# A change to a kernel

A Trainium2 kernel in Tile for eight cores. Each change is traced through the code before it is run; then its result is given, and at the end why.

## The inputs

From the reference program:

~~~python
kernel_name = 'mk_prb_d1_jaxref_r8_f12407'
~~~

The reference program's inputs, by name, type and shape, before any split over the cores:

~~~text
L0_attn_x: bfloat16 [16, 256, 128]
L0_attn_a_log: bfloat16 [128, 16]
L0_attn_b: bfloat16 [128, 16]
L0_attn_c: bfloat16 [128, 16]
L0_attn_dt_w: bfloat16 [128, 128]
L0_attn_dt_b: bfloat16 [128]
L0_attn_conv_w: bfloat16 [128, 1, 3]
L0_attn_conv_b: bfloat16 [128]
L0_ffn_ln_g: bfloat16 [128]
L0_ffn_ln_b: bfloat16 [128]
L0_ffn_Wq: bfloat16 [128, 1024]
L0_ffn_Wk: bfloat16 [128, 1024]
L0_ffn_Wv: bfloat16 [128, 1024]
L0_ffn_q_scale: bfloat16 [16, 1, 64]
L0_ffn_k_scale: bfloat16 [16, 1, 64]
L0_ffn_Wo: bfloat16 [1024, 128]
L0_ffn_gate_w: bfloat16 [128, 8]
L0_ffn_gate_b: bfloat16 [8]
L0_ffn_w1: bfloat16 [8, 128, 512]
L0_ffn_b1: bfloat16 [8, 512]
L0_ffn_w2: bfloat16 [8, 512, 128]
L0_ffn_b2: bfloat16 [8, 128]
~~~

## The kernel

This version passes the check below.

~~~python
import contextlib
import concourse.bass as bass
import concourse.tile as tile
from concourse import mybir
F32 = mybir.dt.float32
BF16 = mybir.dt.bfloat16
ACT = mybir.ActivationFunctionType
ALU = mybir.AluOpType
AX = mybir.AxisListType
NB = 4
HP = 8
NE = 8
FK = 4
DS = 16
LIMIT = 60.0
def input_shard_spec():
    return {"L0_attn_x": (("core_a", "core_b", "hbm"), None, None)}
def kernel(tc, ins, outs):
    nc = tc.nc
    out = outs[0]
    x = ins["L0_attn_x"]
    P = 128
    with (
        tc.sbuf_pool(name="const", bufs=1) as cp,
        tc.sbuf_pool(name="work", bufs=2) as wp,
        tc.psum_pool(name="psM", bufs=2) as psM,
        tc.psum_pool(name="psX", bufs=1) as psX,
        tc.psum_pool(name="psY", bufs=1) as psY,
        contextlib.ExitStack() as wide,
    ):
        psS = wide.enter_context(tc.psum_pool(name="psS", bufs=2))
        def ct(name, shape, dt=BF16):
            return cp.tile(shape, dt, name=name)
        def pm(name, shape, dt=F32):
            return psM.tile(shape, dt, name=name, tag="mm")
        def px(name, shape, dt=F32):
            return psX.tile(shape, dt, name=name, tag="x")
        def after(later, *earlier):
            for e in earlier:
                tc.add_manual_dep(later.ins, e.ins.name, mybir.DependencyInfo(
                    mybir.DependencyClass.NoSync, mybir.DependencyReason.DATA), reason="order on one engine")
        nc.scalar.preload_act_table_set("abs_reciprocal_sqrt_and_small")
        x_sb = ct("x_sb", [P, NB, P])
        nc.sync.dma_start(out=x_sb[:], in_=x.rearrange("b (h p) d -> p (b h) d", p=P))
        wq = ct("wq", [P, 1024])
        wk = ct("wk", [P, 1024])
        wv = ct("wv", [P, 1024])
        cols = ct("cols", [P, 4])
        nc.scalar.dma_start(out=cols[:, 0:1], in_=ins["L0_ffn_ln_g"][:].unsqueeze(1))
        nc.sync.dma_start(out=cols[:, 1:2], in_=ins["L0_ffn_ln_b"][:].unsqueeze(1))
        nc.scalar.dma_start(out=wq[:], in_=ins["L0_ffn_Wq"][:, :])
        nc.scalar.dma_start(out=wk[:], in_=ins["L0_ffn_Wk"][:, :])
        cw = ct("cw", [P, 3])
        nc.sync.dma_start(out=cw[:], in_=ins["L0_attn_conv_w"].rearrange("c o k -> c (o k)"))
        dtw = ct("dtw", [P, P])
        nc.sync.dma_start(out=dtw[:], in_=ins["L0_attn_dt_w"][:, :])
        qk8 = ct("qk8", [HP, 2, P])
        nc.sync.dma_start(out=qk8[:, 0, :], in_=ins["L0_ffn_q_scale"].rearrange("(k h) o d -> k (h o d)", h=2))
        nc.sync.dma_start(out=qk8[:, 1, :], in_=ins["L0_ffn_k_scale"].rearrange("(k h) o d -> k (h o d)", h=2))
        nc.sync.dma_start(out=wv[:], in_=ins["L0_ffn_Wv"][:, :])
        nc.sync.dma_start(out=cols[:, 3:4], in_=ins["L0_attn_conv_b"][:].unsqueeze(1))
        nc.sync.dma_start(out=cols[:, 2:3], in_=ins["L0_attn_dt_b"][:].unsqueeze(1))
        abc = ct("abc", [P, 3, DS])
        for i, n in enumerate(["L0_attn_a_log", "L0_attn_b", "L0_attn_c"]):
            nc.sync.dma_start(out=abc[:, i, :], in_=ins[n][:, :])
        ident = ct("ident", [P, P])
        nc.gpsimd.memset(ident[:], 0.0)
        nc.gpsimd.affine_select(out=ident[:], in_=ident[:], compare_op=ALU.not_equal, fill=1.0, base=0,
                                pattern=[[-1, P]], channel_multiplier=1)
        wz = ct("wz", [P, 512])
        nc.vector.memset(wz[:], 0.0)
        wps = px("wps", [P, 512])
        for i in range(11):
            nc.tensor.matmul(out=wps[:], lhsT=wz[:, 0:P], rhs=wz[:], start=True, stop=True)
        eps = ct("eps", [P, 3], F32)
        nc.vector.memset(eps[:, 0:1], 1e-5)
        nc.vector.memset(eps[:, 1:2], 1e-10)
        nc.vector.memset(eps[:, 2:3], 1e-12)
        xnT = ct("xnT", [P, 2, 258])
        nc.gpsimd.memset(xnT[:, :, 0:258:257], 0.0)
        blk = ct("blk", [P, 64])
        nc.gpsimd.memset(blk[:], 0.0)
        for half in range(2):
            nc.gpsimd.memset(blk[64 * half:64 * half + 64, 32 + half:33 + half], 1.0)
        def stats(src, mv, js, tag):
            for j in js:
                st = wp.tile([P, 6], F32, name="st" + tag, bufs=4)
                nc.vector.bn_stats(out=st[:], in_=src[:, j, :])
                nc.vector.bn_aggr(out=mv[:, j, :], in_=st[:])
        def rsqrt(dst, src, scale, bias):
            return (nc.scalar.activation(out=dst, in_=src, func=ACT.Ln, scale=scale, bias=bias),
                    nc.scalar.activation(out=dst, in_=dst, func=ACT.Exp, scale=-0.5))
        mv = ct("mv", [P, NB, 2], F32)
        stats(x_sb, mv, range(NB), "a")
        r2 = ct("r2", [P, NB], F32)
        r2_done = nc.scalar.activation(out=r2[:], in_=mv[:, :, 1], func=ACT.Abs_reciprocal_sqrt, scale=1.0 + 1e-5, bias=eps[:, 1:2])
        r1 = ct("r1", [P, NB], F32)
        r1_done = nc.scalar.activation(out=r1[:], in_=mv[:, :, 1], func=ACT.Abs_reciprocal_sqrt, bias=eps[:, 0:1])
        after(r1_done, r2_done)
        after(nc.scalar.preload_act_table_set("natural_log_exp_and_others"), r1_done)
        gbf = ct("gbf", [P, 4], F32)
        nc.scalar.copy(out=gbf[:, 0:2], in_=cols[:, 0:2])
        hn = ct("hn", [P, NB, P])
        xn = ct("xn", [P, NB, P])
        hT = ct("hT", [P, NB * P])
        tp = pm("tp", [P, NB, P], BF16)
        for j in range(NB):
            nc.vector.tensor_scalar(out=hn[:, j, :], in0=x_sb[:, j, :], scalar1=mv[:, j, 0:1], scalar2=r2[:, j:j + 1],
                                    op0=ALU.subtract, op1=ALU.mult)
            tr = nc.tensor.transpose(tp[:, j, :], hn[:, j, :], ident[:])
        for j in range(4):
            after(nc.tensor.matmul(out=wps[:], lhsT=wz[:, 0:P], rhs=wz[:], start=True, stop=True), tr)
        rbc = ct("rbc", [P, HP, 2, 512])
        GR = ((0, 1, 2, 3), (4, 5, 6, 7))
        raw = ct("raw", [P, HP, 2, 512])
        va = ct("va", [P, NB, 16, 65])
        pqs, sqs, sss, pvs = {}, {}, {}, {}
        last_rbc = [None]
        def project(hp):
            pq = pqs[hp] = psS.tile([P, 2, 512], F32, name="S", tag="S")
            for qk, w in enumerate((wq, wk)):
                nc.tensor.matmul(out=pq[:, qk, :], lhsT=w[:, hp * P:(hp + 1) * P], rhs=hT[:], start=True, stop=True)
        def keep(hp):
            if hp == 5:
                nc.vector.tensor_copy(out=raw[:, hp], in_=pqs[hp][:])
            else:
                nc.scalar.copy(out=raw[:, hp], in_=pqs[hp][:])
        def square(hp):
            sq = sqs[hp] = wp.tile([P, 2, 512], BF16, name="sq", bufs=4)
            if hp in (4, 6):
                for qk in range(2):
                    nc.gpsimd.tensor_tensor(out=sq[:, qk, :], in0=raw[:, hp, qk, :], in1=raw[:, hp, qk, :], op=ALU.mult)
            else:
                nc.vector.tensor_tensor(out=sq[:], in0=raw[:, hp], in1=raw[:, hp], op=ALU.mult)
        def sums(g, hps):
            if g not in sss:
                sss[g] = px("ss", [P, 512])
            for hp in hps:
                for qk in range(2):
                    c = 32 * (2 * (hp % 2) + qk)
                    m = 32 - 2 * (hp // 2)
                    nc.tensor.matmul(out=sss[g][c:c + 32, :], lhsT=blk[:, m:m + 32], rhs=sqs[hp][:, qk, :],
                                     start=(hp < GR[g][0] + 2), stop=(hp >= GR[g][-1] - 1), tile_position=(0, c))
        def norms(g):
            rl = wp.tile([P, 512], F32, name="rl")
            rn = wp.tile([P, 512], BF16, name="rn")
            nc.scalar.activation(out=rl[:], in_=sss[g][:], func=ACT.Ln, bias=eps[:, 2:3])
            nc.scalar.activation(out=rn[:], in_=rl[:], func=ACT.Exp, scale=-0.5)
            for hp in GR[g]:
                for qk in range(2):
                    r0 = 32 * (2 * (hp % 2) + qk) + 2 * (hp // 2)
                    last_rbc[0] = nc.sync.dma_start(out=rbc[:, hp, qk, :], in_=rn[r0:r0 + 2, :].unsqueeze(1).broadcast_to([2, 64, 512]))
        def values(k, half):
            pv = pvs[k, half] = pm("pv", [P, 512]) if k >= 2 and (k, half) != (2, 1) else psY.tile([P, 512], F32, name="pv", tag="y")
            nc.tensor.matmul(out=pv[:], lhsT=hT[:, k * P:(k + 1) * P], rhs=wv[:, half * 512:(half + 1) * 512], start=True, stop=True)
        def keep_values(k, half, act):
            src = pvs[k, half][:].rearrange("p (h d) -> p h d", d=64)
            dst = va[:, k, 8 * half:8 * half + 8, 0:64]
            if act:
                nc.scalar.copy(out=dst, in_=src)
            else:
                nc.vector.tensor_copy(out=dst, in_=src)
        qT = raw[:, :, 0, :]
        kT = raw[:, :, 1, :]
        def normed(hp, k=True):
            nc.vector.scalar_tensor_tensor(out=qT[:, hp, :], in0=qT[:, hp, :], scalar=ccol[:, hp:hp + 1],
                                           in1=rbc[:, hp, 0, :], op0=ALU.mult, op1=ALU.mult)
            if k:
                nc.vector.tensor_tensor(out=kT[:, hp, :], in0=kT[:, hp, :], in1=rbc[:, hp, 1, :], op=ALU.mult)
        def logits(u):
            hp, b = divmod(u, 2)
            S = Ss[u] = psS.tile([P, 2, 512], F32, name="S", tag="S")
            t0 = b * 256
            for c, k, w in ((0, 0, 256), (256, 128, 128)):
                for h in range(2):
                    s = slice(64 * h, 64 * h + 64)
                    nc.tensor.matmul(out=S[:, h, c:c + w], lhsT=kT[s, hp, t0 + k:t0 + k + 128],
                                     rhs=qT[s, hp, t0 + k:t0 + k + w], start=True, stop=True)
        Ss = {}
        c8 = ct("c8", [HP, P])
        cm = ct("cm", [HP, 1])
        cmx = ct("cmx", [1, 1], F32)
        flag = ct("flag", [1, 1], mybir.dt.int32)
        ccol = ct("ccol", [P, HP], F32)
        cwf = ct("cwf", [P, 3], F32)
        dcw = ct("dcw", [P, 3, P])
        xf = ct("xf", [P, 512])
        dwT = ct("dwT", [P, P])
        dt_ = ct("dt_", [P, 512], F32)
        u = ct("u", [P, 512], F32)
        sp = ct("sp", [P, DS], F32)
        spm = ct("spm", [P, DS], F32)
        wbc = ct("wbc", [P, DS], F32)
        dg = ct("dg", [P, DS, P])
        def dgs(a, b):
            for d in range(a, b):
                nc.gpsimd.tensor_scalar(out=dg[:, d, :], in0=ident[:], scalar1=wbc[:, d:d + 1], scalar2=None, op0=ALU.mult)
        ET = mybir.EngineType
        order = contextlib.ExitStack()
        order.enter_context(tc.manual_schedule(engines={ET.PE, ET.Activation, ET.DVE, ET.Pool}))
        nc.vector.tensor_scalar(out=hT[:], in0=tp[:].rearrange("p k c -> p (k c)"), scalar1=gbf[:, 0:1], scalar2=gbf[:, 1:2],
                                op0=ALU.mult, op1=ALU.add)
        nc.gpsimd.memset(va[:, :, :, 64:65], 1.0)
        nc.gpsimd.tensor_copy(out=cwf[:], in_=cw[:])
        for k in range(2):
            nc.gpsimd.tensor_scalar(out=dcw[:, k, :], in0=ident[:], scalar1=cwf[:, k:k + 1], scalar2=None, op0=ALU.mult)
        for j in range(NB):
            nc.gpsimd.tensor_scalar(out=xn[:, j, :], in0=x_sb[:, j, :], scalar1=mv[:, j, 0:1], scalar2=r1[:, j:j + 1],
                                    op0=ALU.subtract, op1=ALU.mult)
        for k in range(2, 3):
            nc.gpsimd.tensor_scalar(out=dcw[:, k, :], in0=ident[:], scalar1=cwf[:, k:k + 1], scalar2=None, op0=ALU.mult)
        nc.gpsimd.tensor_copy(out=gbf[:, 2:4], in_=cols[:, 2:4])
        nc.gpsimd.tensor_tensor(out=wbc[:], in0=abc[:, 1, :], in1=abc[:, 2, :], op=ALU.mult)
        nc.gpsimd.tensor_scalar(out=spm[:], in0=abc[:, 0, :], scalar1=0.0, scalar2=None, op0=ALU.max)
        dwp = pm("dwp", [P, P], BF16)
        nc.tensor.transpose(dwp[:], dtw[:], ident[:])
        project(0)
        nc.vector.tensor_copy(out=dwT[:], in_=dwp[:])
        project(1)
        nc.vector.scalar_tensor_tensor(out=c8[:], in0=qk8[:, 0, :], scalar=10.0, in1=qk8[:, 1, :], op0=ALU.mult, op1=ALU.mult)
        nc.vector.tensor_reduce(out=cm[:], in_=c8[:], axis=AX.X, op=ALU.max, apply_absolute_value=True)
        cps = pm("cps", [P, HP], BF16)
        nc.tensor.transpose(cps[:], c8[:], ident[0:HP, 0:HP])
        nc.vector.tensor_copy(out=ccol[:], in_=cps[:])
        keep(0)
        square(0)
        project(2)
        keep(1)
        tp2 = pm("tp2", [P, NB, P], BF16)
        for j in range(NB):
            nc.tensor.transpose(tp2[:, j, :], xn[:, j, :], ident[:])
        nc.vector.scalar_tensor_tensor(out=sp[:], in0=abc[:, 0, :], scalar=-1.0, in1=abc[:, 0, :], op0=ALU.mult, op1=ALU.min)
        square(1)
        nc.vector.tensor_copy(out=xnT[:, :, 1:257], in_=tp2[:].rearrange("p (b n) c -> p b (n c)", b=2))
        keep(2)
        project(3)
        values(0, 0)
        keep(3)
        square(2)
        keep_values(0, 0, False)
        xc = pm("xc", [P, 2, 256])
        for k in range(3):
            nc.tensor.matmul(out=xc[:], lhsT=dcw[:, k, :], rhs=xnT[:, :, k:k + 256], start=(k == 0), stop=(k == 2))
        project(4)
        values(0, 1)
        sums(0, (0, 1))
        nc.scalar.activation(out=xf[:], in_=xc[:].rearrange("p b t -> p (b t)"), func=ACT.Identity, bias=gbf[:, 3:4])
        square(3)
        keep(4)
        zp = pm("zp", [P, 512])
        nc.tensor.matmul(out=zp[:], lhsT=dwT[:], rhs=xf[:], start=True, stop=True)
        sums(0, (2, 3))
        project(5)
        keep_values(0, 1, False)
        nc.vector.tensor_scalar(out=dt_[:], in0=zp[:], scalar1=gbf[:, 2:3], scalar2=-40.0, op0=ALU.add, op1=ALU.max)
        norms(0)
        keep(5)
        dgs(0, 6)
        square(4)
        project(6)
        square(5)
        keep(6)
        project(7)
        values(1, 0)
        nc.scalar.activation(out=dt_[:], in_=dt_[:], func=ACT.Exp, scale=-1.0)
        keep(7)
        sums(1, (4, 5))
        square(6)
        keep_values(1, 0, False)
        nc.scalar.activation(out=dt_[:], in_=dt_[:], func=ACT.Ln, bias=1.0)
        nc.scalar.activation(out=sp[:], in_=sp[:], func=ACT.Exp)
        values(1, 1)
        square(7)
        sums(1, (6, 7))
        nc.scalar.activation(out=dt_[:], in_=dt_[:], func=ACT.Exp, scale=-1.0)
        nc.scalar.activation(out=sp[:], in_=sp[:], func=ACT.Ln, bias=1.0)
        keep_values(1, 1, True)
        normed(0)
        norms(1)
        nc.gpsimd.tensor_scalar(out=dt_[:], in0=dt_[:], scalar1=0.1 - 0.001, scalar2=0.001, op0=ALU.mult, op1=ALU.add)
        nc.gpsimd.tensor_tensor(out=sp[:], in0=sp[:], in1=spm[:], op=ALU.add)
        nc.gpsimd.tensor_scalar(out=sp[:], in0=sp[:], scalar1=1e-30, scalar2=-1.0, op0=ALU.max, op1=ALU.mult)
        nc.gpsimd.tensor_tensor(out=u[:], in0=dt_[:], in1=xf[:], op=ALU.mult)
        nc.gpsimd.memset(dt_[:].rearrange("p (b t) -> p b t", b=2)[:, :, 0:1], 1e34)
        logits(0)
        def late(*a, **k):
            after(nc.sync.dma_start(*a, **k), last_rbc[0])
        x_pj = ct("x_pj", [P, NB, P])
        late(out=x_pj[:], in_=x.rearrange("b (q j) d -> (b q) j d", j=NB))
        lnb_bc = ct("lnb_bc", [P, P])
        late(out=lnb_bc[:], in_=ins["L0_ffn_ln_b"][:].unsqueeze(0).broadcast_to([P, P]))
        wo = ct("wo", [P, HP, P])
        late(out=wo[:], in_=ins["L0_ffn_Wo"].rearrange("(k p) d -> p k d", p=P))
        gw = ct("gw", [P, NE])
        late(out=gw[:], in_=ins["L0_ffn_gate_w"][:, :])
        gb = ct("gb", [P, NE])
        late(out=gb[:], in_=ins["L0_ffn_gate_b"][:].unsqueeze(0).broadcast_to([P, NE]))
        b1t = ct("b1t", [NE, 512])
        late(out=b1t[:], in_=ins["L0_ffn_b1"][:, :])
        b2t = ct("b2t", [NE, P])
        late(out=b2t[:], in_=ins["L0_ffn_b2"][:, :])
        w1 = ct("w1", [P, NE, 512])
        w2 = ct("w2", [P, NE, FK, P])
        for e in range(0, NE, 4):
            late(out=w1[:, e:e + 4, :], in_=ins["L0_ffn_w1"][e:e + 4].rearrange("e d f -> d e f"))
            late(out=w2[:, e:e + 4], in_=ins["L0_ffn_w2"][e:e + 4].rearrange("e (p k) d -> p e k d", k=FK))
        lng_bc = ct("lng_bc", [P, P])
        late(out=lng_bc[:], in_=ins["L0_ffn_ln_g"][:].unsqueeze(0).broadcast_to([P, P]))
        o_sb = ct("o_sb", [P, NB, 1024])
        oT = ct("oT", [P, HP, 512])
        dA = ct("dA", [P, DS, 512], F32)
        def probs(u):
            pT = pTs[u] = wp.tile([P, 2, 384], BF16, name="pT", bufs=6)
            nc.scalar.activation(out=pT[:], in_=Ss.pop(u)[:, :, 0:384], func=ACT.Exp)
        def causal(u):
            v = pTs[u][:].rearrange("p h (n c) -> p h n c", c=128)[:, :, 0:3:2, :]
            nc.gpsimd.affine_select(out=v, in_=v, compare_op=ALU.is_ge, fill=0.0, base=0,
                                    pattern=[[0, 2], [0, 2], [1, 128]], channel_multiplier=-1)
        def heads_out(u):
            hp, b = divmod(u, 2)
            pT = pTs.pop(u)
            av = avs[u] = pm("av", [P, 2, 2, 65])
            for h in range(2):
                hh = 2 * hp + h
                nc.tensor.matmul(out=av[:, 0, h, :], lhsT=pT[:, h, 0:128], rhs=va[:, 2 * b, hh, :], start=True, stop=True)
                nc.tensor.matmul(out=av[:, 1, h, :], lhsT=pT[:, h, 128:256], rhs=va[:, 2 * b, hh, :], start=True, stop=False)
                nc.tensor.matmul(out=av[:, 1, h, :], lhsT=pT[:, h, 256:384], rhs=va[:, 2 * b + 1, hh, :], start=False, stop=True)
        def heads_den(u):
            rc = wp.tile([P, 2, 2, 1], F32, name="rc", bufs=3)
            nc.vector.reciprocal(out=rc[:], in_=avs[u][:, :, :, 64:65])
            return rc
        def heads_norm(u, rc):
            hp, b = divmod(u, 2)
            av = avs.pop(u)
            ov = o_sb[:, 2 * b:2 * b + 2, hp * P:(hp + 1) * P].rearrange("p n (h d) -> p n h d", h=2)
            nc.vector.tensor_tensor(out=ov, in0=av[:, :, :, 0:64], in1=rc[:].broadcast_to([P, 2, 2, 64]), op=ALU.mult)
        def flip(hp, alone=False):
            to = tos[hp] = pm("to2", [P, 4, P], BF16) if alone else psY.tile([P, 4, P], BF16, name="to", tag="y")
            for k in range(NB):
                nc.tensor.transpose(to[:, k, :], o_sb[:, k, hp * P:(hp + 1) * P], ident[:])
        def keep_flip(hp):
            src = tos.pop(hp)[:].rearrange("p k c -> p (k c)")
            if hp in ON_ACT:
                nc.scalar.copy(out=oT[:, hp, :], in_=src)
            else:
                nc.vector.tensor_copy(out=oT[:, hp, :], in_=src)
        pTs, avs, tos, s_ds = {}, {}, {}, {}
        wop = [px("wop", [P, 2, P]), None]
        def wo_acc(hp, half):
            if wop[half] is None:
                wop[half] = psS.tile([P, 2, 512], F32, name="S", tag="S")[:, 0, 0:2 * P].rearrange("p (j c) -> p j c", j=2)
            for j in range(2):
                nc.tensor.matmul(out=wop[half][:, j, :], lhsT=oT[:, hp, 2 * half + j:512:NB], rhs=wo[:, hp, :],
                                 start=(hp == 0 and j == 0), stop=(hp == HP - 1), skip_group_check=True)
        def hum(n):
            for _ in range(n):
                nc.tensor.matmul(out=wop[0][:], lhsT=wz[:, 0:P], rhs=wz[:, 0:2 * P], start=False, stop=False, skip_group_check=True)
        def decay(d):
            nc.scalar.activation(out=dA[:, d, :], in_=dt_[:], func=ACT.Exp, scale=sp[:, d:d + 1])
        def scan(d, part=None):
            t = slice(0, 512) if part is None else slice(256 * part, 256 * part + 256)
            if not part:
                s_ds[d] = wp.tile([P, 512], BF16, name="s_d", bufs=13)
            nc.vector.tensor_tensor_scan(out=s_ds[d][:, t], data0=dA[:, d, t], data1=u[:, t], initial=0.0, op0=ALU.mult, op1=ALU.add)
        def collect(d, js=range(NB)):
            for j in js:
                nc.tensor.matmul(out=yacc[:, j, :], lhsT=s_ds[d][:, j:512:NB], rhs=dg[:, d, :], start=False,
                                 stop=(d == DS - 1), skip_group_check=True)
        def warm(n):
            wps = psS.tile([P, 2, 512], F32, name="S", tag="S")
            for _ in range(n):
                nc.tensor.matmul(out=wps[:, 0, :], lhsT=wz[:, 0:P], rhs=wz[:], start=True, stop=True)
        b1c = ct("b1c", [P, FK, NE], F32)
        mv2 = ct("mv2", [P, NB, 2], F32)
        r3 = ct("r3", [P, NB], F32)
        mr = ct("mr", [P, NB, 1], F32)
        h2n = [ct(f"h2n{j}", [P, P]) for j in range(NB)]
        h2T = ct("h2T", [P, 512])
        NU = 2 * HP
        LAG = 3
        ON_ACT = (3, 5)
        WARM = {14: 1, 15: 1, 16: 1, 18: 1}
        NORMED = {1: 4, 5: 5, 7: 6, 11: 7}
        KEEP = {6: 0, 8: 1, 10: 2, 12: 3, 14: 4, 16: 5, 18: 6, 19: 7}
        WO = {7: 0, 9: 1, 11: 2, 13: 3, 15: 4, 17: 5}
        KNORM = {1: 4, 3: 5, 5: 6, 7: 7}
        SCANS = {4: (0,), 8: (1,), 12: (2,)}
        NSA = sum(len(v) for v in SCANS.values())
        DECAYS = {1: (0,), 2: (1,), 4: (2,), 6: (3,), 8: (4,), 9: (5,), 11: (6,), 12: (7,), 14: (8,), 16: (9, 10), 17: (11, 12, 13), 18: (14, 15)}
        for hp in (2, 3):
            nc.gpsimd.tensor_tensor(out=kT[:, hp, :], in0=kT[:, hp, :], in1=rbc[:, hp, 1, :], op=ALU.mult)
        normed(1)
        for s in range(NU + LAG + 1):
            if 0 <= s - LAG < NU - 1:
                heads_out(s - LAG)
            if s == NU + 1:
                heads_out(NU - 1)
            if s + 1 < NU:
                logits(s + 1)
            if s < 2:
                values(2, s)
                values(3, s)
            if s < NU:
                probs(s)
                causal(s)
                if s in KNORM:
                    hp = KNORM[s]
                    nc.gpsimd.tensor_tensor(out=kT[:, hp, :], in0=kT[:, hp, :], in1=rbc[:, hp, 1, :], op=ALU.mult)
            if KEEP.get(s) in ON_ACT:
                keep_flip(KEEP[s])
            if s < 2:
                keep_values(2, s, True)
                keep_values(3, s, False)
                normed(2 + s, False)
            for d in DECAYS.get(s, ()):
                decay(d)
            if 0 <= s - LAG < NU:
                rc = heads_den(s - LAG)
            if s >= LAG + 2 and (s - LAG) % 2 == 0:
                flip((s - LAG - 2) // 2, alone=s == NU + LAG)
            if s == NU + LAG:
                for half in range(2):
                    wo_acc(HP - 2, half)
            if s in KEEP and s < NU + LAG and KEEP[s] not in ON_ACT:
                keep_flip(KEEP[s])
            if 0 <= s - LAG < NU:
                heads_norm(s - LAG, rc)
            if s in NORMED:
                normed(NORMED[s], False)
            if s in WO:
                wo_acc(WO[s], 0)
            for hp in {NU: (0, 1), NU + 1: (2, 3), NU + 2: (4, 5)}.get(s, ()):
                wo_acc(hp, 1)
            if s in WARM:
                hum(WARM[s])
            for d in SCANS.get(s, ()):
                scan(d)
            if s == NU + 2:
                scan(NSA, 0)
            if s == NU + 3:
                keep_flip(HP - 1)
                scan(NSA, 1)
        b1ps = pm("b1ps", [P, FK, NE], BF16)
        for f in range(FK):
            nc.tensor.transpose(b1ps[:, f, :], b1t[:, f:512:FK], ident[0:NE, 0:NE])
        for half in range(2):
            wo_acc(HP - 1, half)
        yacc = psY.tile([P, NB, P], F32, name="yacc", tag="y")
        nc.tensor.matmul(out=yacc[:].rearrange("p k c -> p (k c)"), lhsT=ident[:],
                         rhs=x_pj[:].rearrange("p k c -> p (k c)"), start=True, stop=False, skip_group_check=True)
        nc.tensor.matmul(out=yacc[:], lhsT=ident[:], rhs=lnb_bc[:].unsqueeze(1).broadcast_to([P, NB, P]),
                         start=False, stop=False, skip_group_check=True)
        for d in range(NSA):
            collect(d)
        warm(2)
        dgs(6, DS)
        sts = [wp.tile([P, 6], F32, name="stb", bufs=4) for j in range(NB)]
        for j in range(NB + 1):
            if j < NB:
                nc.vector.bn_stats(out=sts[j][:], in_=wop[j // 2][:, j % 2, :])
            if j:
                nc.vector.bn_aggr(out=mv2[:, j - 1, :], in_=sts[j - 1][:])
        rsqrt(r3[:], mv2[:, :, 1], 1.0, eps[:, 0:1])
        scan(NSA + 1, 0)
        nc.vector.tensor_copy(out=b1c[:], in_=b1ps[:])
        nc.vector.scalar_tensor_tensor(out=mr[:], in0=mv2[:, :, 0:1], scalar=-1.0, in1=r3[:].unsqueeze(2), op0=ALU.mult, op1=ALU.mult)
        tp3 = pm("tp3", [P, NB, P], BF16)
        for j in (0, 2, 1, 3):
            if j < 2:
                nc.vector.tensor_scalar(out=h2n[j][:], in0=wop[0][:, j, :], scalar1=mv2[:, j, 0:1], scalar2=r3[:, j:j + 1],
                                        op0=ALU.subtract, op1=ALU.mult)
            else:
                nc.scalar.activation(out=h2n[j][:], in_=wop[1][:, j - 2, :], func=ACT.Identity, scale=r3[:, j:j + 1], bias=mr[:, j, :])
            nc.tensor.transpose(tp3[:, j, :], h2n[j][:], ident[:])
        scan(NSA + 1, 1)
        table = nc.scalar.preload_act_table_set("gelu_apprx_tanh_and_others")
        warm(2)
        nc.vector.tensor_scalar(out=h2T[:], in0=tp3[:].rearrange("p k c -> p (k c)"), scalar1=gbf[:, 0:1], scalar2=gbf[:, 1:2],
                                op0=ALU.mult, op1=ALU.add)
        scan(NSA + 2)
        wide.close()
        psE = wide.enter_context(tc.psum_pool(name="psE", bufs=1))
        bank = [psE.tile([P, 512], F32, name=f"bank{i}")[:] for i in range(4)]
        hid, po = {}, {}
        def up(i):
            nc.tensor.matmul(out=bank[i % 4], lhsT=w1[:, i // FK, i % FK:512:FK], rhs=h2T[:], start=True, stop=True)
        def gelu(i):
            e, f = divmod(i, FK)
            if f == 0:
                hid[e] = wp.tile([P, FK, 512], BF16, name="hid")
            nc.scalar.activation(out=hid[e][:, f, :], in_=bank[i % 4], func=ACT.Gelu_apprx_tanh, bias=b1c[:, f, e:e + 1])
        def down(i):
            e, f = divmod(i, FK)
            if f == 0:
                po[e] = pm("po", [P, NB, P])
            for j in range(NB):
                nc.tensor.matmul(out=po[e][:, j, :], lhsT=hid[e][:, f, j * P:(j + 1) * P], rhs=w2[:, e, f, :],
                                 start=(f == 0 and j == 0), stop=(f == FK - 1), skip_group_check=True)
        up(0)
        up(1)
        gp = px("gp", [P, NB, NE])
        for j in range(NB):
            nc.tensor.matmul(out=gp[:, j, :], lhsT=h2T[:, j * P:(j + 1) * P], rhs=gw[:], start=True, stop=True)
        up(2)
        collect(NSA)
        collect(NSA + 1)
        gm = ct("gm", [P, NB, 1], F32)
        gs = ct("gs", [P, NB, NE], F32)
        gden = ct("gden", [P, NB, NE], F32)
        gsb = ct("gsb", [P, NB, NE])
        gsT = ct("gsT", [NE, NB, P])
        acc = [ct(f"acc{i}", [P, NB, P], F32) for i in range(2)]
        fin = ct("fin", [P, NB, P], F32)
        G = NE * FK
        mos = {}
        scans = dict(zip((0, 2, 5, 7, 9, 13, 17, 18, 21, 25), range(NSA + 3, DS)))
        collects = dict(zip((4, 6, 9, 13, 15, 17, 19, 21, 23, 25, 26, 27), [(d, j) for d in range(NSA + 3, NSA + 6) for j in range(NB)]))
        def add_expert(e, j, dst):
            nc.vector.scalar_tensor_tensor(out=dst[:, j, :], in0=po[e][:, j, :], scalar=gs[:, j, e:e + 1],
                                           in1=acc[(e - 1) % 2][:, j, :], op0=ALU.mult, op1=ALU.add)
        for i in range(G + 1):
            if i < G:
                gelu(i)
            if i + 3 < G:
                up(i + 3)
            if i >= 1:
                down(i - 1)
            if i == 0:
                collect(NSA + 2)
                nc.vector.tensor_tensor(out=gs[:], in0=gp[:], in1=gb[:].unsqueeze(1).broadcast_to([P, NB, NE]), op=ALU.add)
                nc.vector.tensor_reduce(out=gm[:], in_=gs[:], axis=AX.X, op=ALU.max)
                nc.gpsimd.tensor_tensor(out=gs[:], in0=gs[:], in1=gm[:].broadcast_to([P, NB, NE]), op=ALU.subtract)
            if i == 1:
                nc.scalar.activation(out=gs[:], in_=gs[:], func=ACT.Tanh, scale=0.5)
                nc.gpsimd.tensor_scalar(out=gden[:], in0=gs[:], scalar1=-1.0, scalar2=1.0, op0=ALU.mult, op1=ALU.add)
                nc.gpsimd.tensor_scalar(out=gs[:], in0=gs[:], scalar1=1.0, scalar2=None, op0=ALU.add)
                nc.vector.reciprocal(out=gden[:], in_=gden[:])
                nc.gpsimd.tensor_tensor(out=gs[:], in0=gs[:], in1=gden[:], op=ALU.mult)
            if i == 3:
                nc.vector.tensor_reduce(out=gm[:], in_=gs[:], axis=AX.X, op=ALU.add)
                nc.vector.reciprocal(out=gm[:], in_=gm[:])
                nc.gpsimd.tensor_tensor(out=gs[:], in0=gs[:], in1=gm[:].broadcast_to([P, NB, NE]), op=ALU.mult)
                nc.gpsimd.tensor_copy(out=gsb[:], in_=gs[:])
            e, f = divmod(i - 1, FK)
            if f == FK - 1 and e == NE - 2:
                for j in range(NB):
                    add_expert(e, j, acc[e % 2])
            elif f == FK - 1 and 0 <= e < NE - 2:
                mo = mos[e] = wp.tile([P, NB, P], F32, name="mo", bufs=3)
                nc.vector.tensor_tensor(out=mo[:], in0=po[e][:], in1=gs[:, :, e:e + 1].broadcast_to([P, NB, P]), op=ALU.mult)
                if e == 2:
                    nc.vector.tensor_tensor(out=mo[:], in0=b2s[:], in1=mo[:], op=ALU.add)
                if e:
                    src = mos[0] if e == 1 else acc[(e - 1) % 2]
                    for js in (slice(0, 2), slice(2, 4)) if e == NE - 3 else (slice(0, 4),):
                        nc.gpsimd.tensor_tensor(out=acc[e % 2][:, js], in0=src[:, js], in1=mo[:, js], op=ALU.add)
            if i in scans:
                scan(scans[i])
            if i == 7:
                gtp = px("gtp", [NE, NB, P], BF16)
                for j in range(NB):
                    nc.tensor.transpose(gtp[:, j, :], gsb[:, j, :], ident[:])
            if i == 8:
                nc.vector.tensor_copy(out=gsT[:], in_=gtp[:])
            if i == 11:
                b2s = px("b2s", [P, NB, P])
                for j in range(NB):
                    nc.tensor.matmul(out=b2s[:, j, :], lhsT=gsT[:, j, :], rhs=b2t[:], start=True, stop=True)
            if i == 17:
                cmp_ = px("cmp_", [1, HP], BF16)
                nc.tensor.transpose(cmp_[:], cm[:], ident[0:HP, 0:HP])
            if i == 25:
                nc.vector.tensor_reduce(out=cmx[:], in_=cmp_[:], axis=AX.X, op=ALU.max)
                nc.vector.tensor_scalar(out=flag[:], in0=cmx[:], scalar1=LIMIT, scalar2=None, op0=ALU.is_gt)
            if i in collects:
                collect(collects[i][0], (collects[i][1],))
        for d in range(NSA + 6, DS):
            collect(d)
        nc.scalar.preload_act_table_set("abs_reciprocal_sqrt_and_small")
        mv3 = ct("mv3", [P, NB, 2], F32)
        r4 = ct("r4", [P, NB], F32)
        res = [ct(f"res{i}", [P, 2 * P]) for i in range(2)]
        every = [ct(f"every{i}", [P, 8, 2 * P]) for i in range(2)]
        def last_sum(fast):
            for i in range(2):
                js = (2 * i, 2 * i + 1)
                if fast and i == 0:
                    for j in js:
                        add_expert(NE - 1, j, fin)
                    for j in (2, 3):
                        nc.scalar.mul(out=fin[:, j, :], in_=po[NE - 1][:, j, :], mul=gs[:, j, NE - 1:NE])
                    nc.gpsimd.tensor_tensor(out=fin[:, 2:4], in0=fin[:, 2:4], in1=acc[(NE - 2) % 2][:, 2:4], op=ALU.add)
                sts = [wp.tile([P, 6], F32, name="stc", bufs=4) for j in js]
                for j in js:
                    nc.vector.bn_stats(out=sts[j % 2][:], in_=fin[:, j, :])
                for j in js:
                    nc.vector.bn_aggr(out=mv3[:, j, :], in_=sts[j % 2][:])
                nc.scalar.activation(out=r4[:, js[0]:js[1] + 1], in_=mv3[:, js[0]:js[1] + 1, 1], func=ACT.Abs_reciprocal_sqrt, bias=eps[:, 0:1])
                for j in js:
                    nc.vector.scalar_tensor_tensor(out=fin[:, j, :], in0=fin[:, j, :], scalar=mv3[:, j, 0:1], in1=lng_bc[:],
                                                   op0=ALU.subtract, op1=ALU.mult)
                for j in js:
                    nc.vector.scalar_tensor_tensor(out=res[i][:, (j % 2) * P:(j % 2) * P + P], in0=fin[:, j, :], scalar=r4[:, j:j + 1],
                                                   in1=yacc[:, j, :], op0=ALU.mult, op1=ALU.add)
        last_sum(True)
        order.close()
        ov = out.rearrange("(r b) (q j) d -> (b q) r j d", r=8, j=NB)
        def gather():
            with tc.collective(replica_groups=[list(range(8))], shared_outs=[e[:] for e in every], sems=2) as cc:
                for i in range(2):
                    cc.remote_dma_broadcast_einops(every[i][:], res[i][:], remote_sem=cc.sems[i], repeat="R p f -> S p R f")
                for i in range(2):
                    cc.wait_inc(cc.sems[i], 16, acquire=[every[i][:]])
            for i in range(2):
                for h in range(2):
                    nc.sync.dma_start(out=ov[:, 4 * h:4 * h + 4, 2 * i:2 * i + 2, :],
                                      in_=every[i][:].rearrange("p r (j d) -> p r j d", j=2)[:, 4 * h:4 * h + 4])
        gather()
        def again(psS):
            for hp in range(HP):
                for b in range(2):
                    t0 = b * 256
                    S = psS.tile([P, 2, 512], F32, name="S", tag="S")
                    for h in range(2):
                        s = slice(64 * h, 64 * h + 64)
                        for n in range(2):
                            w = 128 * (n + 1)
                            nc.tensor.matmul(out=S[:, h, 256 * n:256 * n + w], lhsT=qT[s, hp, t0 + 128 * n:t0 + 128 * n + 128],
                                             rhs=kT[s, hp, t0:t0 + w], start=True, stop=True)
                    lg = dA[:, 2 * b:2 * b + 2, :].rearrange("p h (n c) -> p (h n) c", n=2)
                    pr = rbc[:, b, :, :].rearrange("p h (n c) -> p (h n) c", n=2)
                    for h in range(2):
                        nc.vector.tensor_copy(out=lg[:, 2 * h, 0:128], in_=S[:, h, 0:128])
                        nc.vector.memset(lg[:, 2 * h, 128:256], -1e9)
                        nc.vector.tensor_copy(out=lg[:, 2 * h + 1, :], in_=S[:, h, 256:512])
                        for n in range(2):
                            v = lg[:, 2 * h + n, 128 * n:128 * n + 128]
                            nc.gpsimd.affine_select(out=v, in_=v, compare_op=ALU.is_ge, fill=-1e9, base=0,
                                                    pattern=[[-1, 128]], channel_multiplier=1)
                    rm = wp.tile([P, 4, 1], F32, name="rm")
                    nc.vector.tensor_reduce(out=rm[:], in_=lg, axis=AX.X, op=ALU.max)
                    nc.vector.tensor_tensor(out=lg, in0=lg, in1=rm[:].broadcast_to([P, 4, 256]), op=ALU.subtract)
                    nc.scalar.activation(out=lg, in_=lg, func=ACT.Exp)
                    nc.vector.tensor_reduce(out=rm[:], in_=lg, axis=AX.X, op=ALU.add)
                    nc.vector.reciprocal(out=rm[:], in_=rm[:])
                    nc.vector.tensor_tensor(out=pr, in0=lg, in1=rm[:].broadcast_to([P, 4, 256]), op=ALU.mult)
                    pt = pm("pt", [P, 2, 3, P], BF16)
                    for h in range(2):
                        for c, (n, k) in enumerate(((0, 0), (1, 0), (1, 1))):
                            nc.tensor.transpose(pt[:, h, c, :], pr[:, 2 * h + n, 128 * k:128 * k + 128], ident[:])
                    ps = rbc[:, 2 + b, :, 0:384].rearrange("p h (c t) -> p h c t", c=3)
                    nc.vector.tensor_copy(out=ps, in_=pt[:])
                    av = pm("av", [P, 2, 2, 64])
                    for h in range(2):
                        hh = 2 * hp + h
                        nc.tensor.matmul(out=av[:, 0, h, :], lhsT=ps[:, h, 0, :], rhs=va[:, 2 * b, hh, 0:64], start=True, stop=True)
                        nc.tensor.matmul(out=av[:, 1, h, :], lhsT=ps[:, h, 1, :], rhs=va[:, 2 * b, hh, 0:64], start=True, stop=False)
                        nc.tensor.matmul(out=av[:, 1, h, :], lhsT=ps[:, h, 2, :], rhs=va[:, 2 * b + 1, hh, 0:64], start=False, stop=True)
                    nc.vector.tensor_copy(out=o_sb[:, 2 * b:2 * b + 2, hp * P:(hp + 1) * P],
                                          in_=av[:].rearrange("p n h d -> p n (h d)"))
                flip(hp, alone=True)
                keep_flip(hp)
            wo2 = pm("wo2", [P, NB, P])
            for hp in range(HP):
                for j in range(NB):
                    nc.tensor.matmul(out=wo2[:, j, :], lhsT=oT[:, hp, j:512:NB], rhs=wo[:, hp, :],
                                     start=(hp == 0 and j == 0), stop=(hp == HP - 1), skip_group_check=True)
            stats(wo2, mv2, range(NB), "d")
            rsqrt(r3[:], mv2[:, :, 1], 1.0, eps[:, 0:1])
            tp4 = pm("tp4", [P, NB, P], BF16)
            for j in range(NB):
                nc.vector.tensor_scalar(out=h2n[j][:], in0=wo2[:, j, :], scalar1=mv2[:, j, 0:1], scalar2=r3[:, j:j + 1],
                                        op0=ALU.subtract, op1=ALU.mult)
                nc.tensor.transpose(tp4[:, j, :], h2n[j][:], ident[:])
            nc.vector.tensor_scalar(out=h2T[:], in0=tp4[:].rearrange("p k c -> p (k c)"), scalar1=gbf[:, 0:1], scalar2=gbf[:, 1:2],
                                    op0=ALU.mult, op1=ALU.add)
            g2 = pm("g2", [P, NB, NE])
            for j in range(NB):
                nc.tensor.matmul(out=g2[:, j, :], lhsT=h2T[:, j * P:(j + 1) * P], rhs=gw[:], start=True, stop=True)
            nc.vector.tensor_tensor(out=gs[:], in0=g2[:], in1=gb[:].unsqueeze(1).broadcast_to([P, NB, NE]), op=ALU.add)
            nc.vector.tensor_reduce(out=gm[:], in_=gs[:], axis=AX.X, op=ALU.max)
            nc.vector.tensor_tensor(out=gs[:], in0=gs[:], in1=gm[:].broadcast_to([P, NB, NE]), op=ALU.subtract)
            nc.scalar.activation(out=gs[:], in_=gs[:], func=ACT.Exp)
            nc.vector.tensor_reduce(out=gm[:], in_=gs[:], axis=AX.X, op=ALU.add)
            nc.vector.reciprocal(out=gm[:], in_=gm[:])
            nc.vector.tensor_tensor(out=gs[:], in0=gs[:], in1=gm[:].broadcast_to([P, NB, NE]), op=ALU.mult)
            nc.vector.tensor_copy(out=gsb[:], in_=gs[:])
            gt2 = pm("gt2", [NE, NB, P], BF16)
            for j in range(NB):
                nc.tensor.transpose(gt2[:, j, :], gsb[:, j, :], ident[:])
            nc.vector.tensor_copy(out=gsT[:], in_=gt2[:])
            b2p = pm("b2p", [P, NB, P])
            for j in range(NB):
                nc.tensor.matmul(out=b2p[:, j, :], lhsT=gsT[:, j, :], rhs=b2t[:], start=True, stop=True)
            nc.vector.tensor_copy(out=fin[:], in_=b2p[:])
            for e in range(NE):
                hd = wp.tile([P, FK, 512], BF16, name="hid")
                for f in range(FK):
                    up2 = psS.tile([P, 2, 512], F32, name="S", tag="S")
                    nc.tensor.matmul(out=up2[:, 0, :], lhsT=w1[:, e, f:512:FK], rhs=h2T[:], start=True, stop=True)
                    nc.scalar.activation(out=hd[:, f, :], in_=up2[:, 0, :], func=ACT.Gelu_apprx_tanh, bias=b1c[:, f, e:e + 1])
                dn = pm("dn", [P, NB, P])
                for f in range(FK):
                    for j in range(NB):
                        nc.tensor.matmul(out=dn[:, j, :], lhsT=hd[:, f, j * P:(j + 1) * P], rhs=w2[:, e, f, :],
                                         start=(f == 0 and j == 0), stop=(f == FK - 1), skip_group_check=True)
                for j in range(NB):
                    nc.vector.scalar_tensor_tensor(out=fin[:, j, :], in0=dn[:, j, :], scalar=gs[:, j, e:e + 1],
                                                   in1=fin[:, j, :], op0=ALU.mult, op1=ALU.add)
            last_sum(False)
            gather()
        wide.close()
        unsafe = nc.values_load(flag[0:1, 0:1], min_val=0, max_val=1, skip_runtime_bounds_check_because="a comparison gives 0 or 1")
        with tc.If(unsafe > 0):
            with tc.psum_pool(name="psT", bufs=2) as psT:
                again(psT)
~~~

## The check

Each version is built for the chip and then run in the instruction-level simulator with its race detector on. The run must end, and the outputs must be finite and agree with the reference within bounds. A version can fail by a data race, a semaphore race, a deadlock, NaN or inf, wrong values, a read of memory that it has not written, or a refusal by the build. The simulator fills memory that was never written with NaN and refuses most reads of bytes that still belong to an earlier tile. Tile gives a tile its slot at its first write; tiles of one tag take their slots in the order in which the code first writes them, while other ready work may be reordered; a deadlock over slots is found when the kernel is built.

## Change 1, to the kernel above

~~~diff
--- before.py
+++ after.py
@@ -108,7 +108,7 @@
             nc.vector.tensor_scalar(out=hn[:, j, :], in0=x_sb[:, j, :], scalar1=mv[:, j, 0:1], scalar2=r2[:, j:j + 1],
                                     op0=ALU.subtract, op1=ALU.mult)
             tr = nc.tensor.transpose(tp[:, j, :], hn[:, j, :], ident[:])
-        for j in range(4):
+        for j in range(3):
             after(nc.tensor.matmul(out=wps[:], lhsT=wz[:, 0:P], rhs=wz[:], start=True, stop=True), tr)
         rbc = ct("rbc", [P, HP, 2, 512])
         GR = ((0, 1, 2, 3), (4, 5, 6, 7))
@@ -212,9 +212,9 @@
         nc.gpsimd.tensor_copy(out=gbf[:, 2:4], in_=cols[:, 2:4])
         nc.gpsimd.tensor_tensor(out=wbc[:], in0=abc[:, 1, :], in1=abc[:, 2, :], op=ALU.mult)
         nc.gpsimd.tensor_scalar(out=spm[:], in0=abc[:, 0, :], scalar1=0.0, scalar2=None, op0=ALU.max)
+        project(0)
         dwp = pm("dwp", [P, P], BF16)
         nc.tensor.transpose(dwp[:], dtw[:], ident[:])
-        project(0)
         nc.vector.tensor_copy(out=dwT[:], in_=dwp[:])
         project(1)
         nc.vector.scalar_tensor_tensor(out=c8[:], in0=qk8[:, 0, :], scalar=10.0, in1=qk8[:, 1, :], op0=ALU.mult, op1=ALU.mult)
@@ -238,24 +238,23 @@
         keep(3)
         square(2)
         keep_values(0, 0, False)
+        project(4)
         xc = pm("xc", [P, 2, 256])
         for k in range(3):
             nc.tensor.matmul(out=xc[:], lhsT=dcw[:, k, :], rhs=xnT[:, :, k:k + 256], start=(k == 0), stop=(k == 2))
-        project(4)
         values(0, 1)
         sums(0, (0, 1))
+        keep(4)
         nc.scalar.activation(out=xf[:], in_=xc[:].rearrange("p b t -> p (b t)"), func=ACT.Identity, bias=gbf[:, 3:4])
         square(3)
-        keep(4)
+        sums(0, (2, 3))
+        project(5)
         zp = pm("zp", [P, 512])
         nc.tensor.matmul(out=zp[:], lhsT=dwT[:], rhs=xf[:], start=True, stop=True)
-        sums(0, (2, 3))
-        project(5)
         keep_values(0, 1, False)
-        nc.vector.tensor_scalar(out=dt_[:], in0=zp[:], scalar1=gbf[:, 2:3], scalar2=-40.0, op0=ALU.add, op1=ALU.max)
         norms(0)
         keep(5)
-        dgs(0, 6)
+        nc.vector.tensor_scalar(out=dt_[:], in0=zp[:], scalar1=gbf[:, 2:3], scalar2=-40.0, op0=ALU.add, op1=ALU.max)
         square(4)
         project(6)
         square(5)
@@ -274,14 +273,12 @@
         sums(1, (6, 7))
         nc.scalar.activation(out=dt_[:], in_=dt_[:], func=ACT.Exp, scale=-1.0)
         nc.scalar.activation(out=sp[:], in_=sp[:], func=ACT.Ln, bias=1.0)
-        keep_values(1, 1, True)
         normed(0)
+        keep_values(1, 1, False)
         norms(1)
         nc.gpsimd.tensor_scalar(out=dt_[:], in0=dt_[:], scalar1=0.1 - 0.001, scalar2=0.001, op0=ALU.mult, op1=ALU.add)
         nc.gpsimd.tensor_tensor(out=sp[:], in0=sp[:], in1=spm[:], op=ALU.add)
         nc.gpsimd.tensor_scalar(out=sp[:], in0=sp[:], scalar1=1e-30, scalar2=-1.0, op0=ALU.max, op1=ALU.mult)
-        nc.gpsimd.tensor_tensor(out=u[:], in0=dt_[:], in1=xf[:], op=ALU.mult)
-        nc.gpsimd.memset(dt_[:].rearrange("p (b t) -> p b t", b=2)[:, :, 0:1], 1e34)
         logits(0)
         def late(*a, **k):
             after(nc.sync.dma_start(*a, **k), last_rbc[0])
@@ -383,12 +380,12 @@
         NORMED = {1: 4, 5: 5, 7: 6, 11: 7}
         KEEP = {6: 0, 8: 1, 10: 2, 12: 3, 14: 4, 16: 5, 18: 6, 19: 7}
         WO = {7: 0, 9: 1, 11: 2, 13: 3, 15: 4, 17: 5}
-        KNORM = {1: 4, 3: 5, 5: 6, 7: 7}
+        KNORM = {0: 2, 1: 3, 2: 4, 4: 5, 6: 6, 8: 7}
         SCANS = {4: (0,), 8: (1,), 12: (2,)}
         NSA = sum(len(v) for v in SCANS.values())
         DECAYS = {1: (0,), 2: (1,), 4: (2,), 6: (3,), 8: (4,), 9: (5,), 11: (6,), 12: (7,), 14: (8,), 16: (9, 10), 17: (11, 12, 13), 18: (14, 15)}
-        for hp in (2, 3):
-            nc.gpsimd.tensor_tensor(out=kT[:, hp, :], in0=kT[:, hp, :], in1=rbc[:, hp, 1, :], op=ALU.mult)
+        nc.gpsimd.tensor_tensor(out=u[:], in0=dt_[:], in1=xf[:], op=ALU.mult)
+        nc.gpsimd.memset(dt_[:].rearrange("p (b t) -> p b t", b=2)[:, :, 0:1], 1e34)
         normed(1)
         for s in range(NU + LAG + 1):
             if 0 <= s - LAG < NU - 1:
@@ -445,6 +442,7 @@
             nc.tensor.transpose(b1ps[:, f, :], b1t[:, f:512:FK], ident[0:NE, 0:NE])
         for half in range(2):
             wo_acc(HP - 1, half)
+        dgs(0, DS)
         yacc = psY.tile([P, NB, P], F32, name="yacc", tag="y")
         nc.tensor.matmul(out=yacc[:].rearrange("p k c -> p (k c)"), lhsT=ident[:],
                          rhs=x_pj[:].rearrange("p k c -> p (k c)"), start=True, stop=False, skip_group_check=True)
@@ -453,7 +451,6 @@
         for d in range(NSA):
             collect(d)
         warm(2)
-        dgs(6, DS)
         sts = [wp.tile([P, 6], F32, name="stb", bufs=4) for j in range(NB)]
         for j in range(NB + 1):
             if j < NB:
~~~

### Trace

1. The diff, hunk by hunk.
 - Warm matmuls on `wps` (psX tag "x") after `tr`: four become three.
 - `project(0)` (psS "S") moves ahead of the `dwp` transpose (psM "mm").
 - `project(4)` moves ahead of `xc`, and `keep(4)` ahead of `xf`. `sums(0,(2,3))` and `project(5)` move ahead of `zp`, and the DVE `dt_` goes behind `norms(0)`/`keep(5)`. `dgs(0, 6)` leaves.
 - `keep_values(1,1)` goes from ACT to DVE, behind `normed(0)`. `u` and the 1e34 memset leave.
 - `KNORM` becomes {0:2, 1:3, 2:4, 4:5, 6:6, 8:7}, and the pre-loop pair hp 2, 3 goes. `u` and the memset arrive before `normed(1)`.
 - `dgs(0, DS)` comes ahead of `yacc`; `dgs(6, DS)` goes.

2. Warm matmuls. `wps` is read by nobody and each matmul has `start=True`, so the count carries no value. The next "x" tile is `ss`, written later on the same PE queue. Closed.

3. `project(0)` first. It reads `hT`, whose DVE write is the first instruction under the manual order, and `wq`, `wk`, which come by DMA. On DVE, `dwT` follows `hT`, while its producer on PE follows `project(0)`; nothing in `project(0)` waits for `dwT`. The "mm" order remains tp, dwp, cps, tp2, xc, zp. Closed.

4. Can the new PE order cycle with ACT or DVE over the two "S" slots?
 - Slots alternate: pq0 and pq2 and pq4 and pq6 in one, pq1, pq3, pq5, pq7 in the other.
 - `project(4)` needs `keep(2)`, which ACT issues before `keep(3)`. `project(5)` needs `keep(3)`, ahead of `keep(4)` on ACT.
 - PE now runs project(4), xc, values(0,1), sums(0,(0,1)), sums(0,(2,3)), project(5), zp.
 - `values(0,1)` needs the single "y" slot, freed by DVE `keep_values(0,0)` behind `square(2)`, which needs only `keep(2)`.
 - `sums(0,(2,3))` needs `square(3)` on DVE, which needs `keep(3)`.
 - `zp` needs `xf`; ACT has `keep(4)` then `xf`, needing project(4) and xc, both earlier on PE.
 No edge points back.

5. DVE after that: square(3), keep_values(0,1), `keep(5)` (the hp == 5 branch is DVE), `dt_`, square(5). `keep(5)` needs project(5); `dt_` needs `zp`, issued next on PE. ACT `norms(0)` needs only the group-0 sums. `project(7)` needs `keep(5)`, and `project(6)` needs `keep(4)`. `zp` keeps its "mm" bank longer, but the next "mm" tiles are the `pv` tiles of k >= 2 at s = 0. The first reader of `dt_`, the ACT Exp, is written after the DVE write. Closed.

6. `sq` has four buffers: sq4 (Pool) takes sq0's slot, freed by `sums(0,(0,1))`; sq6 takes sq2's, freed by `sums(0,(2,3))`. Both sums precede on PE and wait on nothing of Pool's later work.

7. `keep_values(1,1,False)`: DVE reads fp32 PSUM and writes bf16 SBUF, which the Trainium skill's PSUM page permits. It waits behind `normed(0)`, which waits for the rbc DMA from `norms(0)`; that needs sums(0) only. PE `sums(1,(6,7))` needs `square(7)`, ahead on DVE. The next "y" tile, `values(2,1)` at s = 1, waits for this copy with no return edge. `va[:,1]` is first read by `heads_out(0)` at s = 3. Closed.

8. Is `dt_` final before `decay(0)` at s = 1? The Pool order is still affine `dt_`, `sp`, then `u` reading `dt_`, then the memset, all before the loop. `decay` is written later, as is `scan(0)` at s = 4. The 1e34 column still lands after `u`. Closed.

9. Are keys normed before use? `logits(s + 1)` precedes the KNORM line in a trip.
 - hp 2: logits(4) at s = 3, normed at 0. hp 3: logits(6) at s = 5, normed at 1.
 - hp 4: s = 7 against 2. hp 5: s = 9 against 4. hp 6: s = 11 against 6. hp 7: logits(14) at s = 13 against 8.
 Each hp from 2 to 7 occurs once; 0 and 1 come from `normed`. Queries are untouched.
 Pool waits: kT(2) sits behind `causal(0)`, which needs probs(0) and logits(0), both earlier. At s = 3 PE needs causal(0) and kT(2), neither waiting for that trip. The six `pT` buffers first bind at probs(6), freed by heads_out(0) at s = 3. No cycle.

10. `dgs(0, DS)`: `dg` is read only in `collect`, whose first call comes after it; all sixteen slices are written. `wbc` and `ident` are constant by then, and `dg` is a const tile, so no slot is awaited. Removing the early six leaves no reader stranded.

11. Weighing: no new memory, no changed operand form, no missing writer and no cyclic wait. The riskiest move is the keys' norm inside the loop, closed by KNORM 8 → hp 7 against logits(14) at s = 13; next is `dg`, closed by `dgs(0, DS)` ahead of `for d in range(NSA)`. The forecast is a pass.

Verdict before the run: it passes the check (chance of passing: 94 in 100).

### Result

The version passed the check.

## Why change 1 passed

A near version read memory that it had not written, or went out of bounds:

~~~text
concourse.bass_interp.WorkerFailure: Worker process crashed during simulation: 1 (exit code 1), 2 (exit code 1), 3 (exit code 1), 4 (exit code 1), 5 (exit code 1), 6 (exit code 1), 7 (exit code 1), 8 (exit code 1)
Worker 1 raised RuntimeError: Attempt to read data for sbuf tensor dg_218 (id: 48) accessed memory that's uninitialized
(The other workers' errors are in this exception's `raised`, and on stderr.)
~~~

From that version to this one:

~~~diff
--- before.py
+++ after.py
@@ -249,7 +249,7 @@
         square(3)
         sums(0, (2, 3))
+        project(5)
         zp = pm("zp", [P, 512])
         nc.tensor.matmul(out=zp[:], lhsT=dwT[:], rhs=xf[:], start=True, stop=True)
-        project(5)
         keep_values(0, 1, False)
         norms(0)
@@ -443,4 +443,5 @@
         for half in range(2):
             wo_acc(HP - 1, half)
+        dgs(0, DS)
         yacc = psY.tile([P, NB, P], F32, name="yacc", tag="y")
         nc.tensor.matmul(out=yacc[:].rearrange("p k c -> p (k c)"), lhsT=ident[:],
@@ -451,5 +452,4 @@
             collect(d)
         warm(2)
-        dgs(0, DS)
         sts = [wp.tile([P, 6], F32, name="stb", bufs=4) for j in range(NB)]
         for j in range(NB + 1):
~~~

The easiest break was `dg`. The change removes `dgs(0, 6)`, which in the passing kernel filled slices 0 to 5 long before any use, and removes the later `dgs(6, DS)`. `collect` passes `rhs=dg[:, d, :]`, and its first calls are `for d in range(NSA)`, with NSA = 3, so slices 0, 1 and 2 are read there. The version writes all sixteen slices with `dgs(0, DS)`, placed ahead of `yacc` and so ahead of those calls.

The rule comes from the check and the message: a matmul's read of a tile, as in `collect`, must follow, in the code, a write of the same bytes. Tile draws a dependency from a write already traced; it cannot make an earlier read wait for a write that the code issues later.

The near version had `dgs(0, DS)` after `warm(2)`, behind the three collects. Its message names it: "sbuf tensor dg_218 ... accessed memory that's uninitialized". The first such read is likely `collect(0)`; the message gives no instruction. In the passing kernel `dgs(6, DS)` could stand there because slices 0 to 2 were already written by `dgs(0, 6)`. The other difference, `project(5)` ahead of `zp`, touches no `dg` bytes.

The trace in hindsight. Step 10 decided it: "whose first call comes after it; all sixteen slices are written" names the right read and write, and step 11 ranks `dg` only second, behind the key norms. Step 5 is right, though brief, at "the next "mm" tiles are the `pv` tiles of k >= 2 at s = 0": these are (2, 0) and (3, 0), which take the two "mm" slots after `xc` and `zp`. At s = 1, (3, 1) follows in "mm" and (2, 1) goes to psY. The simulator pass settles the doubts on slots, waits and key order for the simulator; the chip was not run.

To carry over. When a change moves the only writes of a constant tile, find the first read of each slice, in calls through helpers too, and check that the code issues the write before it.
